# Reordered prologue: blur strips, LoRA products, edge chain and the first octet's convolution

A Trainium2 kernel in raw Bass, reviewed for correctness before it was run.

## The reference

~~~python
import numpy as np
import jax
import jax.numpy as jnp
def _softmax(x, axis=-1):
    return jax.nn.softmax(x, axis=axis)
def _gelu(x):
    return jax.nn.gelu(x, approximate=True)
def _silu(x):
    return jax.nn.silu(x)
def _sigmoid(x):
    return jax.nn.sigmoid(x)
def _layernorm(x, axis=-1, eps=1e-05):
    m = jnp.mean(x, axis=axis, keepdims=True)
    v = jnp.var(x, axis=axis, keepdims=True)
    return (x - m) / jnp.sqrt(v + eps)
def _scatter_add(tgt, idx, src, axis=0):
    return tgt.at[idx].add(src)
def _segment_sum(src, seg, n):
    return jax.ops.segment_sum(src, seg, n)
kernel_name = 'mk_adaln_ffn_d1_seqx_r8_67c5cd'
def setup_inputs(seed: int=0):
    np.random.seed(seed)
    _w = jnp.asarray
    def _rec_inputs():
        import jax
        import jax.numpy as jnp
        _rk = jax.random.key(seed)
        x = -0.0003929 + 0.9999 * jax.random.normal(jax.random.fold_in(_rk, 1), (64, 32, 512), jnp.float32)
        _lenS = 32 - jax.random.randint(jax.random.fold_in(_rk, 7), (64,), 0, max(1, 32 // 4) + 1, jnp.int32)
        _lenS2 = 32 - jax.random.randint(jax.random.fold_in(_rk, 8), (64,), 0, max(1, 32 // 4) + 1, jnp.int32)
        cond_512 = 0.00782532 + 1.00527 * jax.random.normal(jax.random.fold_in(_rk, 11), (64, 64), jnp.float32)
        return (x, cond_512)
    x, cond_512 = _rec_inputs()
    def _L0_cond_setup():
        import jax, jax.numpy as jnp
        from jax import lax
        import numpy as np
        CIN, COUT, K, STYLE_DIM = (32, 32, 3, 64)
        N_LAYERS = 4
        TYPES = ('same', 'upsample', 'same', 'downsample')
        SCALE = 1.0 / float(np.sqrt(CIN * K ** 2))
        EPS = 1e-08
        _BK = np.array([1.0, 3.0, 3.0, 1.0], dtype=np.float32)
        BLUR_K = _BK / _BK.sum()
        def _blur(x, kern, pad):
            B, C, _ = x.shape
            xp = jnp.pad(x, ((0, 0), (0, 0), (pad[0], pad[1])))
            w = jnp.broadcast_to(kern.astype(x.dtype)[None, None, :], (C, 1, kern.shape[0]))
            return lax.conv_general_dilated(xp, w, (1,), 'VALID', feature_group_count=C, dimension_numbers=('NCH', 'OIH', 'NCH'))
        def _conv_same(x, w):
            p = (K - 1) // 2
            return lax.conv_general_dilated(x[None], w, (1,), [(p, p)], dimension_numbers=('NCH', 'OIH', 'NCH'))[0]
        def _conv_down(x, w):
            return lax.conv_general_dilated(x[None], w, (2,), 'VALID', dimension_numbers=('NCH', 'OIH', 'NCH'))[0]
        def _conv_up(x, w_t):
            return lax.conv_transpose(x[None], w_t, (2,), 'VALID', dimension_numbers=('NCH', 'IOH', 'NCH'), transpose_kernel=True)[0]
        def _layer(x, style, w, b, mw, mb, typ):
            s = style @ mw.T + mb
            weight = SCALE * w * s[:, None, :, None]
            demod = lax.rsqrt(jnp.sum(weight * weight, axis=(2, 3)) + EPS)
            weight = weight * demod[:, :, None, None]
            blur_k = jnp.asarray(BLUR_K)
            if typ == 'same':
                out = jax.vmap(_conv_same)(x, weight) + b[None, :, None]
            elif typ == 'upsample':
                out = jax.vmap(_conv_up)(x, weight.transpose(0, 2, 1, 3)) + b[None, :, None]
                out = _blur(out, 2.0 * blur_k, (1, 1))
            elif typ == 'downsample':
                xb = _blur(x, blur_k, (2, 2))
                out = jax.vmap(_conv_down)(xb, weight) + b[None, :, None]
            else:
                raise NotImplementedError(typ)
            return out
        key = jax.random.key(seed)
        ks = jax.random.split(key, 6)
        B, L = (16, 512)
        return {'x': jax.random.normal(ks[0], (B, CIN, L), dtype=jnp.float32), 'style': jax.random.normal(ks[1], (B, STYLE_DIM), dtype=jnp.float32), 'weights': jax.random.normal(ks[2], (N_LAYERS, COUT, CIN, K), dtype=jnp.float32), 'biases': jax.random.normal(ks[3], (N_LAYERS, COUT), dtype=jnp.float32) * 0.1, 'mod_w': jax.random.normal(ks[4], (N_LAYERS, CIN, STYLE_DIM), dtype=jnp.float32) / np.sqrt(STYLE_DIM), 'mod_b': 1.0 + 0.1 * jax.random.normal(ks[5], (N_LAYERS, CIN), dtype=jnp.float32)}
    _L0_cond_all = _L0_cond_setup()
    _L0_cond_in = {k: v for k, v in _L0_cond_all.items() if k in ('weights', 'biases', 'mod_w', 'mod_b')}
    del _L0_cond_all
    def _L0_ffn_setup():
        import jax, jax.numpy as jnp
        import numpy as np
        B_, S, D_IN, D_OUT = (4, 256, 512, 512)
        N, RANK, ALPHA = (8, 16, 32)
        SCALE = ALPHA / RANK
        key = jax.random.key(seed)
        kx, ka, kb, kw, kbias = jax.random.split(key, 5)
        x = jax.random.normal(kx, (B_, S, D_IN), dtype=jnp.float32)
        lora_A = jax.random.normal(ka, (N, RANK, D_IN), dtype=jnp.float32) * (1.0 / np.sqrt(D_IN))
        lora_B = jax.random.normal(kb, (N, D_OUT, RANK), dtype=jnp.float32) * (1.0 / np.sqrt(RANK))
        W = jax.random.normal(kw, (D_OUT, D_IN), dtype=jnp.float32) * (1.0 / np.sqrt(D_IN))
        bias = jax.random.normal(kbias, (D_OUT,), dtype=jnp.float32) * 0.01
        lora_weights = jnp.full((N,), 1.0 / N, dtype=jnp.float32)
        return {'x': x, 'lora_A': lora_A, 'lora_B': lora_B, 'W': W, 'bias': bias, 'lora_weights': lora_weights}
    _L0_ffn_all = _L0_ffn_setup()
    _L0_ffn_in = {k: v for k, v in _L0_ffn_all.items() if k in ('lora_A', 'lora_B', 'W', 'bias', 'lora_weights')}
    del _L0_ffn_all
    return {'x': x, 'cond_512': cond_512, 'L0_cond_weights': _L0_cond_in['weights'], 'L0_cond_biases': _L0_cond_in['biases'], 'L0_cond_mod_w': _L0_cond_in['mod_w'], 'L0_cond_mod_b': _L0_cond_in['mod_b'], 'L0_ffn_lora_A': _L0_ffn_in['lora_A'], 'L0_ffn_lora_B': _L0_ffn_in['lora_B'], 'L0_ffn_W': _L0_ffn_in['W'], 'L0_ffn_bias': _L0_ffn_in['bias'], 'L0_ffn_lora_weights': _L0_ffn_in['lora_weights']}
def reference(x, cond_512, L0_cond_weights, L0_cond_biases, L0_cond_mod_w, L0_cond_mod_b, L0_ffn_lora_A, L0_ffn_lora_B, L0_ffn_W, L0_ffn_bias, L0_ffn_lora_weights):
    import jax
    import jax.numpy as jnp
    def _L0_cond_ref(x, style, weights, biases, mod_w, mod_b):
        import jax, jax.numpy as jnp
        from jax import lax
        import numpy as np
        CIN, COUT, K, STYLE_DIM = (32, 32, 3, 64)
        N_LAYERS = 4
        TYPES = ('same', 'upsample', 'same', 'downsample')
        SCALE = 1.0 / float(np.sqrt(CIN * K ** 2))
        EPS = 1e-08
        _BK = np.array([1.0, 3.0, 3.0, 1.0], dtype=np.float32)
        BLUR_K = _BK / _BK.sum()
        def _blur(x, kern, pad):
            B, C, _ = x.shape
            xp = jnp.pad(x, ((0, 0), (0, 0), (pad[0], pad[1])))
            w = jnp.broadcast_to(kern.astype(x.dtype)[None, None, :], (C, 1, kern.shape[0]))
            return lax.conv_general_dilated(xp, w, (1,), 'VALID', feature_group_count=C, dimension_numbers=('NCH', 'OIH', 'NCH'))
        def _conv_same(x, w):
            p = (K - 1) // 2
            return lax.conv_general_dilated(x[None], w, (1,), [(p, p)], dimension_numbers=('NCH', 'OIH', 'NCH'))[0]
        def _conv_down(x, w):
            return lax.conv_general_dilated(x[None], w, (2,), 'VALID', dimension_numbers=('NCH', 'OIH', 'NCH'))[0]
        def _conv_up(x, w_t):
            return lax.conv_transpose(x[None], w_t, (2,), 'VALID', dimension_numbers=('NCH', 'IOH', 'NCH'), transpose_kernel=True)[0]
        def _layer(x, style, w, b, mw, mb, typ):
            s = style @ mw.T + mb
            weight = SCALE * w * s[:, None, :, None]
            demod = lax.rsqrt(jnp.sum(weight * weight, axis=(2, 3)) + EPS)
            weight = weight * demod[:, :, None, None]
            blur_k = jnp.asarray(BLUR_K)
            if typ == 'same':
                out = jax.vmap(_conv_same)(x, weight) + b[None, :, None]
            elif typ == 'upsample':
                out = jax.vmap(_conv_up)(x, weight.transpose(0, 2, 1, 3)) + b[None, :, None]
                out = _blur(out, 2.0 * blur_k, (1, 1))
            elif typ == 'downsample':
                xb = _blur(x, blur_k, (2, 2))
                out = jax.vmap(_conv_down)(xb, weight) + b[None, :, None]
            else:
                raise NotImplementedError(typ)
            return out
        out = x
        for i, typ in enumerate(TYPES):
            out = _layer(out, style, weights[i], biases[i], mod_w[i], mod_b[i], typ)
        return out
    def _L0_ffn_ref(x, lora_A, lora_B, W, bias, lora_weights):
        import jax, jax.numpy as jnp
        import numpy as np
        B_, S, D_IN, D_OUT = (4, 256, 512, 512)
        N, RANK, ALPHA = (8, 16, 32)
        SCALE = ALPHA / RANK
        h = jnp.einsum('bsd,nrd->nbsr', x, lora_A)
        coef = (SCALE * lora_weights)[:, None, None]
        lora_out = jnp.einsum('nbsr,nor->bso', h, lora_B * coef)
        base = jnp.einsum('bsd,od->bso', x, W) + bias
        return base + lora_out
    x = x + _L0_ffn_ref(_L0_cond_ref(x, cond_512, L0_cond_weights, L0_cond_biases, L0_cond_mod_w, L0_cond_mod_b), L0_ffn_lora_A, L0_ffn_lora_B, L0_ffn_W, L0_ffn_bias, L0_ffn_lora_weights)
    return x
_drawn_inputs = setup_inputs
def setup_inputs(seed=0):
    import zlib
    import numpy as np
    out = dict(_drawn_inputs(seed))
    spreads = {'L0_ffn_lora_weights': (0.125, 0.2)}
    factors = {'L0_ffn_bias': 7.827}
    for name, (base, spread) in spreads.items():
        noise = np.random.default_rng([zlib.crc32(name.encode()), seed]).standard_normal(out[name].shape)
        drawn = base * np.exp(spread * noise) if base else spread * noise
        out[name] = jnp.asarray(drawn.astype(out[name].dtype))
    for name, factor in factors.items():
        out[name] = (out[name] * factor).astype(out[name].dtype)
    return out
~~~

## The kernel before

This version passed the check below.

~~~python
from contextlib import ExitStack
import numpy as np
import concourse.bass as bass
from concourse import mybir
F32 = mybir.dt.float32
ALU = mybir.AluOpType
ACT = mybir.ActivationFunctionType
B, C, L = 64, 32, 512
LAYERS, K, STYLE = 4, 3, 64
RANKS = 128
P = 128
POS = P // C
J = L // POS
OCT = 8
QUAD = 4
NOCT = B // OCT
HALVES = OCT // QUAD
TAPS = 6
SCALE = 1.0 / float(np.sqrt(C * K ** 2))
LORA_SCALE = 32 / 16
EPS = 1e-8
BLUR = [1 / 8, 3 / 8, 3 / 8, 1 / 8]
W0T, W2T, W1F, W0F, W1T, W2F, W3F = range(7)
def build(nc, wpack, style, cols, lora_a, lora_b, wt, bias, x_blocks, x_edges, x_rows, out):
    ctx = ExitStack()
    with ctx:
        def sb(name, shape):
            return ctx.enter_context(nc.sbuf_tensor(name, shape, F32))
        def pb(name, shape):
            return ctx.enter_context(nc.psum_tensor(name, shape, F32))
        def sem(name):
            return ctx.enter_context(nc.semaphore(name))
        w_sb = sb("w_sb", [P, 7, K * C])
        style_sb = sb("style_sb", [STYLE, LAYERS * P + B])
        cols_sb = sb("cols_sb", [P, 9])
        lora_a_sb = sb("lora_a_sb", [P, J, POS])
        lora_b_sb = sb("lora_b_sb", [P, L])
        w_eff = sb("w_eff", [P, POS, L])
        bias_sb = sb("bias_sb", [P, L])
        x_edge = sb("x_edge", [P, 4, B])
        x_half = [sb(f"x_half{h}", [P, QUAD, J + 2]) for h in range(HALVES)]
        blur1 = sb("blur1", [P, TAPS * C])
        blur1r = sb("blur1r", [P, TAPS * C])
        blur3r = sb("blur3r", [P, TAPS * C])
        s0t = sb("s0t", [P, 8 * C])
        s2t = sb("s2t", [P, 6 * C])
        s1t = sb("s1t", [P, 10 * C])
        s0f = sb("s0f", [P, 12 * C])
        s2f = sb("s2f", [P, 12 * C])
        s1f = sb("s1f", [P, 16 * C])
        s3f = sb("s3f", [P, 10 * C])
        w3_taps = sb("w3_taps", [P, 2, C])
        sty = sb("sty", [P, LAYERS, B])
        sty2 = sb("sty2", [P, LAYERS, B])
        root = sb("root", [P, LAYERS, B])
        root01 = sb("root01", [P, B])
        dem1 = sb("dem1", [P, B])
        dem2 = sb("dem2", [P, B])
        dem3 = sb("dem3", [P, B])
        eps_col = sb("eps_col", [P, 1])
        act_warm = sb("act_warm", [P, 1])
        wsq = sb("wsq", [C, LAYERS, K, C])
        wsum2 = sb("wsum2", [C, LAYERS, C])
        wsum2r = sb("wsum2r", [C, LAYERS, POS, C])
        sc_t = sb("sc_t", [P, B])
        sc_v = sb("sc_v", [P, B])
        sc_y0 = sb("sc_y0", [P, B])
        bs_y0 = sb("bs_y0", [P, B])
        bs_v = sb("bs_v", [P, B])
        bs_t = sb("bs_t", [P, B])
        bs_end = sb("bs_end", [P, B])
        out_scale = sb("out_scale", [P, B // QUAD])
        out_const = sb("out_const", [P, B // QUAD])
        const_rep = sb("const_rep", [P, B])
        a_t = sb("a_t", [P, 2, OCT, C])
        a_v = sb("a_v", [P, 2, OCT, C])
        a_y0 = sb("a_y0", [P, 2, OCT, C])
        taps = sb("taps", [P, 3, POS, OCT, C])
        e_x = sb("e_x", [P, 4, B])
        e_y0 = sb("e_y0", [P, 7, B])
        e_v = sb("e_v", [P, 8, B])
        e_t = sb("e_t", [P, 8, B])
        e_const = sb("e_const", [P, B])
        e_diff = sb("e_diff", [P, 2, B])
        e_out = sb("e_out", [P, P])
        ident = sb("ident", [P, P])
        y_half = [sb(f"y_half{h}", [P, POS, QUAD, C]) for h in range(HALVES)]
        r_half = [sb(f"r_half{h}", [P, L]) for h in range(HALVES)]
        o_half = [sb(f"o_half{h}", [P, L]) for h in range(HALVES)]
        coef = sb("coef", [P, 1])
        lora_bc = sb("lora_bc", [P, L])
        w_part = sb("w_part", [P, 2, L])
        w_fold = sb("w_fold", [P, L])
        w_total = sb("w_total", [P, L])
        ones = sb("ones", [P, P])
        ps_y = [pb(f"ps_y{h}", [P, L]) for h in range(HALVES)]
        ps_z = [pb(f"ps_z{h}", [P, L]) for h in range(HALVES)]
        ps_av = pb("ps_av", [P, L])
        ps_ay0 = pb("ps_ay0", [P, L])
        ps_h = pb("ps_h", [P, L])
        ps_h4 = pb("ps_h4", [P, L])
        LORA_ORDER = list(range(POS))
        LORA_BANK = [ps_ay0, ps_h, ps_h4, ps_y[1]]
        e_dram = nc.dram_tensor("edge_rows", [2, POS, B, C], F32, kind="Internal").ap()
        ld_style = sem("ld_style")
        ld_cols = sem("ld_cols")
        ld_w = sem("ld_w")
        ld_xe = sem("ld_xe")
        ld_wt = sem("ld_wt")
        ld_lora_a = sem("ld_lora_a")
        ld_lora_b = sem("ld_lora_b")
        ld_bias = sem("ld_bias")
        ld_x = [sem(f"ld_x{h}") for h in range(HALVES)]
        ld_r = [sem(f"ld_r{h}") for h in range(HALVES)]
        zeroed = sem("zeroed")
        taps_zeroed = sem("taps_zeroed")
        ident_zero = sem("ident_zero")
        ident_ready = sem("ident_ready")
        strip_t = sem("strip_t")
        strip_s1t = sem("strip_s1t")
        strip_f = sem("strip_f")
        ve = sem("ve")
        coef_ready = sem("coef_ready")
        sty_ready = sem("sty_ready")
        demod_in = sem("demod_in")
        blur3_ready = sem("blur3_ready")
        blur1_ready = sem("blur1_ready")
        sty_mm = sem("sty_mm")
        dem_mm = sem("dem_mm")
        rooted = sem("rooted")
        lora_mm = sem("lora_mm")
        lora_added = sem("lora_added")
        w_parts = sem("w_parts")
        wfold_ready = sem("wfold_ready")
        wtot_mm = sem("wtot_mm")
        wtot_copied = sem("wtot_copied")
        e_in = sem("e_in")
        edge_mm = sem("edge_mm")
        e_stage = sem("e_stage")
        turned_mm = sem("turned_mm")
        lora_ready = sem("lora_ready")
        e_rows = sem("e_rows")
        edge_written = sem("edge_written")
        at_ready = sem("at_ready")
        av_mm = sem("av_mm")
        av_ready = sem("av_ready")
        ay0_mm = sem("ay0_mm")
        ay0_ready = sem("ay0_ready")
        h_mm = sem("h_mm")
        h_ready = sem("h_ready")
        taps_in = sem("taps_in")
        taps_in2 = sem("taps_in2")
        conv_mm = [sem(f"conv_mm{h}") for h in range(HALVES)]
        y_ready = [sem(f"y_ready{h}") for h in range(HALVES)]
        ends_in = [sem(f"ends_in{h}") for h in range(HALVES)]
        z_mm = [sem(f"z_mm{h}") for h in range(HALVES)]
        r_biased = [sem(f"r_biased{h}") for h in range(HALVES)]
        r_const = [sem(f"r_const{h}") for h in range(HALVES)]
        o_ready = [sem(f"o_ready{h}") for h in range(HALVES)]
        stored = [sem(f"stored{h}") for h in range(HALVES)]
        block = ctx.enter_context(nc.Block())
        def window(strip, first, n=POS):
            return strip[:, first * C:(first + n) * C]
        def over_c(t, n=C):
            return t.unsqueeze(2).broadcast_to([P, OCT, n])
        def every_other(t, q, k0):
            return t[q, :].rearrange("c (k o) -> c k o", o=C)[:, k0:min(k0 + 5, TAPS):2, :]
        @block.sync
        def _(sp):
            sp.dma_start(style_sb[:, :], style).then_inc(ld_style, 16)
            sp.dma_start(w_sb[:, :, :].rearrange("p k f -> p (k f)"), wpack).then_inc(ld_w, 16)
            sp.dma_start(x_edge[:, :, :], x_edges).then_inc(ld_xe, 16)
            sp.dma_start(w_eff[:, :, :].rearrange("p q o -> p (q o)"), wt).then_inc(ld_wt, 16)
            sp.wait_ge(zeroed, 1)
            for h in range(HALVES):
                sp.dma_start(x_half[h][:, :, 1:1 + J], x_blocks[:, h * QUAD:(h + 1) * QUAD, :]).then_inc(ld_x[h], 16)
            for h in range(HALVES):
                sp.dma_start(r_half[h][:, :], x_rows[h * P:(h + 1) * P, :]).then_inc(ld_r[h], 16)
            def shift_taps(n):
                sp.wait_ge(h_ready, n + 1)
                for q in range(1, POS):
                    sp.dma_start(taps[q * C:P, :, q, :, :], taps[0:P - q * C, :, 0, :, :]).then_inc(taps_in, 16)
                    sp.dma_start(taps[0:q * C, 1:3, q, :, :], taps[P - q * C:P, 0:2, 0, :, :]).then_inc(taps_in2, 16)
            shift_taps(0)
            sp.wait_ge(e_rows, 1)
            for side in range(2):
                sp.dma_start(e_dram[side].rearrange("q b c -> b q c"),
                             e_out[side * B:(side + 1) * B, :].rearrange("b (q c) -> b q c", q=POS)).then_inc(edge_written, 16)
            def octet(i, last):
                if not last:
                    for h in range(HALVES):
                        sp.wait_ge(conv_mm[h], i + 1)
                        sp.dma_start(x_half[h][:, :, 1:1 + J],
                                     x_blocks[:, bass.ds((i + 1) * OCT + h * QUAD, QUAD), :]).then_inc(ld_x[h], 16)
                    shift_taps(i + 1)
                for h in range(HALVES):
                    sp.wait_ge(o_ready[h], i + 1)
                    sp.dma_start(out[bass.ds((i * HALVES + h) * P, P), :], o_half[h][:, :]).then_inc(stored[h], 16)
                    if not last:
                        sp.dma_start(r_half[h][:, :],
                                     x_rows[bass.ds(((i + 1) * HALVES + h) * P, P), :]).then_inc(ld_r[h], 16)
            with sp.Fori(0, NOCT - 1) as i:
                octet(i, False)
            octet(NOCT - 1, True)
            for h in range(HALVES):
                sp.wait_ge(stored[h], 16 * NOCT)
        @block.gpsimd
        def _(pool):
            nc.gpsimd.memset(eps_col[:, :], EPS)
            for t in (blur3r, blur1r, blur1, s2t, s0t, s0f, s1t, s2f, s3f, s1f):
                nc.gpsimd.memset(t[:, :], 0.0)
            for h in range(HALVES):
                nc.gpsimd.memset(x_half[h][:, :, 0:J + 2:J + 1], 0.0)
            nc.gpsimd.memset(ones[:, :], 1.0).then_inc(zeroed, 1)
            pool.wait_ge(zeroed, 1)
            pool.wait_ge(ld_w, 16)
            for strip, kind in ((s2t, W2T), (s0t, W0T)):
                for p in range(POS):
                    q = slice(p * C, (p + 1) * C)
                    nc.gpsimd.tensor_copy(strip[q, p * C:(p + K) * C], w_sb[q, kind, :]).then_inc(strip_t, 1)
            pool.wait_ge(strip_t, 2 * POS)
            pool.wait_ge(ld_xe, 16)
            pool.wait_ge(sty_ready, 1)
            nc.gpsimd.tensor_tensor(e_x[:, :, :], x_edge[:, :, :], sty[:, 0:1, :].broadcast_to([P, 4, B]),
                                    ALU.mult).then_inc(e_in, 1)
            pool.wait_ge(e_in, 1)
            nc.gpsimd.memset(taps[:, 2, 0, :, :], 0.0)
            nc.gpsimd.memset(taps[:, 0, :, :, :], 0.0).then_inc(taps_zeroed, 1)
            nc.gpsimd.memset(ident[:, :], 0.0).then_inc(ident_zero, 1)
            pool.wait_ge(ident_zero, 1)
            nc.gpsimd.affine_select(out=ident[:, :], in_=ident[:, :], compare_op=ALU.not_equal, fill=1.0, base=0,
                                    pattern=[[-1, P]], channel_multiplier=1).then_inc(ident_ready, 1)
            pool.wait_ge(ident_ready, 1)
            pool.wait_ge(lora_added, POS)
            for k in range(2):
                nc.gpsimd.tensor_tensor(w_part[:, k, :], w_eff[:, 2 * k, :], w_eff[:, 2 * k + 1, :],
                                        ALU.add).then_inc(w_parts, 1)
                pool.wait_ge(w_parts, k + 1)
            nc.gpsimd.tensor_tensor(w_fold[:, :], w_part[:, 0, :], w_part[:, 1, :], ALU.add).then_inc(wfold_ready, 1)
            pool.wait_ge(wfold_ready, 1)
            pool.wait_ge(ld_bias, 16)
            def octet(i):
                for h in range(HALVES):
                    pool.wait_ge(ld_r[h], 16 * (i + 1))
                    nc.gpsimd.tensor_tensor(r_half[h][:, :], r_half[h][:, :], bias_sb[:, :],
                                            ALU.add).then_inc(r_biased[h], 1)
                    pool.wait_ge(r_biased[h], i + 1)
            with pool.Fori(0, NOCT) as i:
                octet(i)
        @block.scalar
        def _(act):
            act.dma_start(cols_sb[:, :], cols).then_inc(ld_cols, 16)
            act.dma_start(lora_b_sb[:, :], lora_b).then_inc(ld_lora_b, 16)
            act.dma_start(lora_a_sb[:, :, :].rearrange("r j q -> r (j q)"), lora_a).then_inc(ld_lora_a, 16)
            act.dma_start(bias_sb[:, :], bias.broadcast_to([P, L])).then_inc(ld_bias, 16)
            act.wait_ge(zeroed, 1)
            nc.scalar.activation(act_warm[:, :], eps_col[:, :], ACT.Sqrt)
            act.wait_ge(ld_cols, 16)
            nc.scalar.mul(coef[:, :], cols_sb[:, 8:9], LORA_SCALE).then_inc(coef_ready, 1)
            act.wait_ge(coef_ready, 1)
            act.wait_ge(ld_lora_b, 16)
            nc.scalar.activation(lora_bc[:, :], lora_b_sb[:, :], ACT.Copy, scale=coef[:, 0:1]).then_inc(lora_ready, 1)
            def place(strip, at, src, n):
                for p in range(POS):
                    q = slice(p * C, (p + 1) * C)
                    nc.scalar.activation(strip[q, at(p) * C:(at(p) + n) * C].rearrange("c (k o) -> c k o", o=C),
                                         src(p, q), ACT.Copy).then_inc(strip_f, 1)
            act.wait_ge(ld_w, 16)
            place(s0f, lambda p: p + 3, lambda p, q: w_sb[q, W0F, :].rearrange("c (k o) -> c k o", o=C), K)
            act.wait_ge(dem_mm, 1)
            nc.scalar.activation(root[:, :, :].rearrange("p l b -> p (l b)"), ps_z[1][:, 0:LAYERS * B],
                                 ACT.Sqrt, bias=eps_col[:, :]).then_inc(rooted, 1)
            place(s2f, lambda p: p + 3, lambda p, q: w_sb[q, W2F, :].rearrange("c (k o) -> c k o", o=C), K)
            act.wait_ge(blur3_ready, 1)
            place(s3f, lambda p: p // 2 + 3, lambda p, q: every_other(blur3r, q, 3 - p + 2 * (p // 2 - 1)), 3)
            act.wait_ge(blur1_ready, 1)
            place(s1f, lambda p: 2 * p + 2, lambda p, q: blur1[q, :].rearrange("c (k o) -> c k o", o=C), TAPS)
            def octet(i):
                for h in range(HALVES):
                    act.wait_ge(conv_mm[h], i + 1)
                    if not isinstance(i, int):
                        act.wait_ge(z_mm[h], i)
                    nc.scalar.activation(y_half[h][:, :, :, :].rearrange("j q b c -> j b q c"),
                                         ps_y[h][:, :].rearrange("j (b q c) -> j b q c", b=QUAD, q=POS),
                                         ACT.Copy).then_inc(y_ready[h], 1)
                    if isinstance(i, int):
                        act.wait_ge(edge_written, 32)
                    act.wait_ge(y_ready[h], i + 1)
                    act.dma_start(y_half[h][0:P:P - 1, :, :, :],
                                  e_dram[:, :, bass.ds(i * OCT + h * QUAD, QUAD), :]
                                  ).then_inc(ends_in[h], 16)
            octet(0)
            with act.Fori(1, NOCT) as i:
                octet(i)
        @block.vector
        def _(dve):
            done = [0]
            def link(ins):
                done[0] += 1
                ins.then_inc(ve, 1)
                dve.wait_ge(ve, done[0])
            V = nc.vector
            dve.wait_ge(sty_mm, 1)
            dve.wait_ge(ld_cols, 16)
            for l in range(LAYERS):
                last = V.tensor_scalar(sty[:, l, :], ps_z[0][:, l * B:(l + 1) * B], cols_sb[:, l:l + 1], SCALE,
                                       ALU.add, ALU.mult)
            last.then_inc(sty_ready, 1)
            dve.wait_ge(ld_w, 16)
            flat = wsq[:, :, :, :].rearrange("p l k c -> p (l k c)")
            w4 = w_sb[0:C, W0F:W3F + 1, :].rearrange("p l f -> p (l f)")
            link(V.tensor_tensor(flat, w4, w4, ALU.mult))
            V.tensor_tensor(sty2[:, :, :], sty[:, :, :], sty[:, :, :], ALU.mult)
            link(V.tensor_tensor(wsum2[:, :, :], wsq[:, :, 0, :], wsq[:, :, 1, :], ALU.add))
            V.tensor_tensor(wsum2r[:, :, :, :], wsum2[:, :, :].unsqueeze(2).broadcast_to([C, LAYERS, POS, C]),
                            wsq[:, :, 2, :].unsqueeze(2).broadcast_to([C, LAYERS, POS, C]),
                            ALU.add).then_inc(demod_in, 1)
            def blur(j, *kernels, signal=None):
                for dst, kind, gain in kernels:
                    part = dst[:, j * C:(j + K) * C]
                    last = V.scalar_tensor_tensor(part, w_sb[:, kind, :], gain * BLUR[j], part, ALU.mult, ALU.add)
                if signal is None:
                    link(last)
                else:
                    last.then_inc(signal, 1)
            dve.wait_ge(zeroed, 1)
            for j in range(len(BLUR)):
                blur(j, (blur3r, W3F, 1.0), (blur1r, W1T, 2.0))
            for p in range(POS):
                q = slice(p * C, (p + 1) * C)
                src = blur3r[q, :].rearrange("c (k o) -> c k o", o=C)[:, 3 - p:6 - p:2, :]
                last = V.tensor_copy(w3_taps[q, :, :], src)
            last.then_inc(blur3_ready, 1)
            dve.wait_ge(rooted, 1)
            link(V.reciprocal(dem2[:, :], root[:, 2, :]))
            link(V.tensor_tensor(sc_t[:, :], sty[:, 3, :], dem2[:, :], ALU.mult))
            def start_taps(col):
                for slot in range(2):
                    last = V.tensor_tensor(a_t[:, slot, :, :],
                                           w3_taps[:, slot, :].unsqueeze(1).broadcast_to([P, OCT, C]),
                                           over_c(sc_t[:, col]), ALU.mult)
                last.then_inc(at_ready, 1)
            start_taps(slice(0, OCT))
            for p in range(POS):
                q = slice(p * C, (p + 1) * C)
                first = {0: -2, 1: -1, 2: -1, 3: 0}[p]
                last = V.tensor_copy(s1t[q, (first + 4) * C:(first + 7) * C].rearrange("c (k o) -> c k o", o=C),
                                     every_other(blur1r, q, 4 - p + 2 * first))
            last.then_inc(strip_s1t, 1)
            V.tensor_tensor(root01[:, :], root[:, 0, :], root[:, 1, :], ALU.mult)
            link(V.tensor_tensor(sc_v[:, :], sty[:, 2, :], sty[:, 1, :], ALU.mult))
            def scale_av(col):
                V.tensor_tensor(a_v[:, :, :, :], ps_av[:, :].rearrange("p (s b c) -> p s b c", s=2, b=OCT),
                                sc_v[:, col].unsqueeze(1).unsqueeze(3).broadcast_to([P, 2, OCT, C]),
                                ALU.mult).then_inc(av_ready, 1)
            def scale_ay0(col):
                V.tensor_tensor(a_y0[:, :, :, :], ps_ay0[:, :].rearrange("p (s b c) -> p s b c", s=2, b=OCT),
                                sc_y0[:, col].unsqueeze(1).unsqueeze(3).broadcast_to([P, 2, OCT, C]),
                                ALU.mult).then_inc(ay0_ready, 1)
            def scale_h(col):
                V.tensor_tensor(taps[:, 0:2, 0, :, :], ps_h[:, :].rearrange("p (s b c) -> p s b c", s=2, b=OCT),
                                sty[:, 0, col].unsqueeze(1).unsqueeze(3).broadcast_to([P, 2, OCT, C]), ALU.mult)
                V.tensor_tensor(taps[0:C, 2, 0, :, :], ps_h4[0:C, 0:OCT * C].rearrange("p (b c) -> p b c", b=OCT),
                                sty[0:C, 0, col].unsqueeze(2).broadcast_to([C, OCT, C]),
                                ALU.mult).then_inc(h_ready, 1)
            def add_lora(q):
                dve.wait_ge(lora_mm, LORA_ORDER.index(q) + 1)
                dve.wait_ge(ld_wt, 16)
                V.tensor_tensor(w_eff[:, q, :], w_eff[:, q, :], LORA_BANK[q][:, :], ALU.add).then_inc(lora_added, 1)
            V.reciprocal(dem1[:, :], root[:, 1, :])
            dve.wait_ge(av_mm, 1)
            scale_av(slice(0, OCT))
            link(V.reciprocal(sc_y0[:, :], root01[:, :]))
            link(V.tensor_scalar(bs_y0[:, :], dem1[:, :], cols_sb[:, 4:5], None, ALU.mult))
            V.tensor_copy(e_y0[:, 0:7:3, :], bs_y0[:, :].unsqueeze(1).broadcast_to([P, 3, B]))
            for j in range(len(BLUR)):
                blur(j, (blur1, W1F, 2.0), signal=blur1_ready if j == len(BLUR) - 1 else None)
            add_lora(0)
            dve.wait_ge(edge_mm, 1)
            two = [P, 2, B]
            y0_left, y0_right = e_y0[:, 2:6:3, :], e_y0[:, 1:5:3, :]
            for k, dst in ((0, y0_left), (1, y0_right)):
                last = V.tensor_tensor(dst, ps_y[0][:, 2 * k * B:2 * (k + 1) * B].rearrange("p (k b) -> p k b", b=B),
                                       sc_y0[:, :].unsqueeze(1).broadcast_to(two), ALU.mult)
            link(last)
            for dst in (y0_left, y0_right):
                last = V.tensor_tensor(dst, dst, bs_y0[:, :].unsqueeze(1).broadcast_to(two), ALU.add)
            last.then_inc(e_stage, 1)
            dve.wait_ge(ay0_mm, 1)
            scale_ay0(slice(0, OCT))
            add_lora(1)
            add_lora(2)
            V.tensor_scalar(bs_end[:, :], sty[:, 2, :], cols_sb[:, 5:6], -2.0 * BLUR[0], ALU.mult, ALU.mult)
            V.tensor_scalar(bs_v[:, :], sty[:, 2, :], cols_sb[:, 5:6], 2.0, ALU.mult, ALU.mult)
            link(V.tensor_scalar(bs_t[:, :], sty[:, 3, :], cols_sb[:, 6:7], None, ALU.mult))
            dve.wait_ge(h_mm, 1)
            dve.wait_ge(taps_zeroed, 1)
            scale_h(slice(0, OCT))
            def end_stage(dst, src, scale, shift):
                eight = [P, 8, B]
                link(V.tensor_tensor(dst[:, :, :], src[:, :].rearrange("p (k b) -> p k b", b=B),
                                     scale[:, :].unsqueeze(1).broadcast_to(eight), ALU.mult))
                return V.tensor_tensor(dst[:, :, :], dst[:, :, :], shift[:, :].unsqueeze(1).broadcast_to(eight),
                                       ALU.add)
            dve.wait_ge(edge_mm, 2)
            link(end_stage(e_v, ps_z[0], sc_v, bs_v))
            V.tensor_tensor(e_v[0:C, 0, :], e_v[0:C, 0, :], bs_end[0:C, :], ALU.add)
            V.tensor_tensor(e_v[P - C:P, 7, :], e_v[P - C:P, 7, :], bs_end[P - C:P, :],
                            ALU.add).then_inc(e_stage, 1)
            start_taps(slice(OCT, 2 * OCT))
            add_lora(3)
            V.reciprocal(dem3[:, :], root[:, 3, :])
            dve.wait_ge(edge_mm, 3)
            end_stage(e_t, ps_z[1], sc_t, bs_t).then_inc(e_stage, 1)
            dve.wait_ge(edge_mm, 4)
            link(V.tensor_copy(e_const[:, :], ps_y[0][:, B:2 * B]))
            V.tensor_tensor(e_diff[:, :, :], ps_y[0][:, 0:3 * B].rearrange("p (k b) -> p k b", b=B)[:, 0:3:2, :],
                            e_const[:, :].unsqueeze(1).broadcast_to(two), ALU.subtract).then_inc(e_stage, 1)
            link(V.tensor_tensor(const_rep[:, :], e_const[:, :], dem3[:, :], ALU.mult))
            dve.wait_ge(turned_mm, 1)
            V.tensor_copy(e_out[:, :], ps_z[1][:, 0:P]).then_inc(e_rows, 1)
            for r in range(QUAD):
                q = slice(r * C, (r + 1) * C)
                V.tensor_copy(out_scale[q, :], dem3[q, r:B:QUAD])
                last = V.tensor_scalar(out_const[q, :], const_rep[q, r:B:QUAD], cols_sb[q, 7:8], None, ALU.add)
            link(last)
            def copy_w_total():
                dve.wait_ge(wtot_mm, 1)
                V.tensor_copy(w_total[:, :], ps_z[0][:, :]).then_inc(wtot_copied, 1)
                dve.wait_ge(wtot_copied, 1)
            def octet(i, walk=True, start=True):
                def col(n):
                    return slice(n * OCT, (n + 1) * OCT) if isinstance(n, int) else bass.ds(n * OCT, OCT)
                def row(t, h):
                    return t[:, bass.ds(i * HALVES + h, 1)]
                def add_const(h):
                    dve.wait_ge(r_biased[h], i + 1)
                    V.scalar_tensor_tensor(r_half[h][:, :], w_total[:, :], row(out_const, h), r_half[h][:, :],
                                           ALU.mult, ALU.add).then_inc(r_const[h], 1)
                if walk:
                    dve.wait_ge(av_mm, i + 2)
                    scale_av(col(i + 1))
                first = isinstance(i, int) and i == 0
                if not first:
                    add_const(0)
                if walk:
                    dve.wait_ge(ay0_mm, i + 2)
                    scale_ay0(col(i + 1))
                if first:
                    copy_w_total()
                    add_const(0)
                add_const(1)
                if walk:
                    dve.wait_ge(h_mm, i + 2)
                    scale_h(col(i + 1))
                if start:
                    start_taps(col(i + 2))
                for h in range(HALVES):
                    dve.wait_ge(z_mm[h], i + 1)
                    dve.wait_ge(r_const[h], i + 1)
                    if not (isinstance(i, int) and i == 0):
                        dve.wait_ge(stored[h], 16 * i)
                    V.scalar_tensor_tensor(o_half[h][:, :], ps_z[h][:, :], row(out_scale, h), r_half[h][:, :],
                                           ALU.mult, ALU.add).then_inc(o_ready[h], 1)
            octet(0)
            with dve.Fori(1, NOCT - 2) as i:
                octet(i)
            octet(NOCT - 2, start=False)
            octet(NOCT - 1, walk=False, start=False)
        @block.tensor
        def _(pe):
            mm = nc.tensor.matmul
            pe.wait_ge(ld_style, 16)
            for l in range(LAYERS):
                last = mm(ps_z[0][:, l * B:(l + 1) * B], style_sb[:, l * P:(l + 1) * P],
                          style_sb[:, LAYERS * P:], start=True, stop=True)
            last.then_inc(sty_mm, 1)
            pe.wait_ge(lora_ready, 1)
            pe.wait_ge(ld_lora_a, 16)
            for q in LORA_ORDER:
                mm(LORA_BANK[q][:, :], lora_a_sb[:, :, q], lora_bc[:, :],
                   start=True, stop=True).then_inc(lora_mm, 1)
            pe.wait_ge(demod_in, 1)
            for l in range(LAYERS):
                last = mm(ps_z[1][:, l * B:(l + 1) * B], wsum2r[:, l, :, :].rearrange("i r o -> i (r o)"),
                          sty2[0:C, l, :], start=True, stop=True)
            last.then_inc(dem_mm, 1)
            def walk_t_to_v():
                va, vb = ps_av[:, 0:OCT * C], ps_av[:, OCT * C:]
                mm(va, window(s2t, 0), a_t[:, 1, :, :].rearrange("p b c -> p (b c)"), start=True, stop=True)
                mm(vb, window(s2t, 2), a_t[:, 0, :, :].rearrange("p b c -> p (b c)"),
                   start=True, stop=True).then_inc(av_mm, 1)
            def walk_v_to_y0():
                a, b = (a_v[:, s, :, :].rearrange("p b c -> p (b c)") for s in range(2))
                lo, hi = ps_ay0[:, 0:OCT * C], ps_ay0[:, OCT * C:]
                mm(lo, window(s1t, 2), a, start=True, stop=False)
                mm(lo, window(s1t, 0), b, start=False, stop=True)
                mm(hi, window(s1t, 6), a, start=True, stop=False)
                mm(hi, window(s1t, 4), b, start=False, stop=True).then_inc(ay0_mm, 1)
            def walk_y0_to_x():
                a, b = (a_y0[:, s, :, :].rearrange("p b c -> p (b c)") for s in range(2))
                lo, hi = ps_h[:, 0:OCT * C], ps_h[:, OCT * C:]
                mm(ps_h4[0:C, 0:OCT * C], window(s0t, 4, 1), b, start=True, stop=True)
                mm(lo, window(s0t, 0), a, start=True, stop=True)
                mm(hi, window(s0t, 4), a, start=True, stop=False)
                mm(hi, window(s0t, 0), b, start=False, stop=True).then_inc(h_mm, 1)
            def accumulate(*terms):
                for k, (dst, w, m) in enumerate(terms):
                    last = mm(dst, w, m, start=(k == 0), stop=(k == len(terms) - 1))
                return last
            def blocks(t, first, n, step=1):
                return t[:, first:first + (n - 1) * step + 1:step, :]
            def banked(ps, first, n, step=1):
                return blocks(ps[:, :].rearrange("p (k b) -> p k b", b=B), first, n, step)
            pe.wait_ge(strip_t, POS)
            pe.wait_ge(at_ready, 1)
            walk_t_to_v()
            pe.wait_ge(strip_f, POS)
            pe.wait_ge(e_in, 1)
            p0 = ps_y[0]
            accumulate((banked(p0, 0, 4), window(s0f, 4), blocks(e_x, 0, 4)),
                       (banked(p0, 0, 2, 2), window(s0f, 0), blocks(e_x, 1, 2, 2)),
                       (banked(p0, 1, 2, 2), window(s0f, 8), blocks(e_x, 0, 2, 2))).then_inc(edge_mm, 1)
            pe.wait_ge(av_ready, 1)
            pe.wait_ge(strip_s1t, 1)
            pe.wait_ge(lora_added, 1)
            walk_v_to_y0()
            pe.wait_ge(e_stage, 1)
            pe.wait_ge(strip_f, 4 * POS)
            p1 = ps_z[0]
            accumulate((banked(p1, 0, 4), window(s1f, 4), blocks(e_y0, 2, 4)),
                       (banked(p1, 1, 3), window(s1f, 12), blocks(e_y0, 0, 3)))
            accumulate((banked(p1, 4, 4), window(s1f, 8), blocks(e_y0, 1, 4)),
                       (banked(p1, 4, 3), window(s1f, 0), blocks(e_y0, 4, 3))).then_inc(edge_mm, 1)
            pe.wait_ge(ay0_ready, 1)
            pe.wait_ge(strip_t, 2 * POS)
            pe.wait_ge(lora_added, 3)
            walk_y0_to_x()
            pe.wait_ge(e_stage, 2)
            p2 = ps_z[1]
            accumulate((banked(p2, 0, 8), window(s2f, 4), blocks(e_v, 0, 8)),
                       (banked(p2, 0, 3), window(s2f, 0), blocks(e_v, 5, 3)),
                       (banked(p2, 5, 3), window(s2f, 8), blocks(e_v, 0, 3)),
                       (banked(p2, 4, 2), window(s2f, 0), blocks(e_v, 2, 2)),
                       (banked(p2, 2, 2), window(s2f, 8), blocks(e_v, 4, 2)),
                       (banked(p2, 6, 1), window(s2f, 0), blocks(e_v, 1, 1)),
                       (banked(p2, 1, 1), window(s2f, 8), blocks(e_v, 6, 1)),
                       ).then_inc(edge_mm, 1)
            pe.wait_ge(e_stage, 3)
            accumulate(
                       (banked(p0, 0, 3), window(s3f, 4), blocks(e_t, 0, 3)),
                       (banked(p0, 0, 3), window(s3f, 2), blocks(e_t, 5, 3)),
                       (banked(p0, 0, 1), window(s3f, 0), blocks(e_t, 3, 1)),
                       (banked(p0, 1, 1), window(s3f, 0), blocks(e_t, 1, 1)),
                       (banked(p0, 2, 1), window(s3f, 6), blocks(e_t, 4, 1)),
                       (banked(p0, 1, 1), window(s3f, 6), blocks(e_t, 6, 1)),
                       ).then_inc(edge_mm, 1)
            def turn_ends():
                pe.wait_ge(e_stage, 4)
                pe.wait_ge(ident_ready, 1)
                nc.tensor.transpose(ps_z[1][:, 0:P], e_diff[:, :, :].rearrange("p s b -> p (s b)"),
                                    ident[:, :]).then_inc(turned_mm, 1)
            def sum_w():
                pe.wait_ge(wfold_ready, 1)
                mm(ps_z[0][:, :], ones[:, :], w_fold[:, :], start=True, stop=True).then_inc(wtot_mm, 1)
            def convolve(h):
                for b in range(QUAD):
                    s = h * QUAD + b
                    for g in range(3):
                        last = mm(ps_y[h][:, b * P:(b + 1) * P], x_half[h][:, b, g:g + J],
                                  taps[:, g, :, s, :], start=(g == 0), stop=(g == 2))
                last.then_inc(conv_mm[h], 1)
            def feed_forward(h):
                for q in range(POS):
                    last = mm(ps_z[h][:, :], y_half[h][:, q, :, :].rearrange("j b c -> j (b c)"), w_eff[:, q, :],
                              start=(q == 0), stop=(q == POS - 1))
                last.then_inc(z_mm[h], 1)
            def octet(i, last_octet):
                first_octet = isinstance(i, int) and i == 0
                if not last_octet:
                    pe.wait_ge(at_ready, i + 2)
                    walk_t_to_v()
                if first_octet:
                    turn_ends()
                pe.wait_ge(ld_x[0], 16 * (i + 1))
                pe.wait_ge(taps_in, 48 * (i + 1))
                pe.wait_ge(taps_in2, 48 * (i + 1))
                convolve(0)
                if not last_octet:
                    pe.wait_ge(av_ready, i + 2)
                    walk_v_to_y0()
                if first_octet:
                    pe.wait_ge(lora_added, POS)
                pe.wait_ge(ld_x[1], 16 * (i + 1))
                convolve(1)
                if first_octet:
                    sum_w()
                if not last_octet:
                    pe.wait_ge(ay0_ready, i + 2)
                    walk_y0_to_x()
                for h in range(HALVES):
                    pe.wait_ge(ends_in[h], 16 * (i + 1))
                    if first_octet and h == 0:
                        pe.wait_ge(wtot_copied, 1)
                    if not first_octet:
                        pe.wait_ge(o_ready[h], i)
                    feed_forward(h)
            octet(0, False)
            with pe.Fori(1, NOCT - 1) as i:
                octet(i, False)
            octet(NOCT - 1, True)
_OUT = (B, C, L)
def kernel(**inputs):
    import concourse.bacc as bacc
    from concourse.bass_utils import run_bass_kernel_spmd
    a = {k: np.asarray(v) for k, v in inputs.items()}
    w = a["L0_cond_weights"]
    rev = w[:, :, :, ::-1]
    kinds = [w[0].transpose(0, 2, 1), w[2].transpose(0, 2, 1), w[1].transpose(0, 2, 1),
             rev[0].transpose(1, 2, 0), rev[1].transpose(1, 2, 0), rev[2].transpose(1, 2, 0),
             rev[3].transpose(1, 2, 0)]
    wpack = np.tile(np.stack(kinds, 1).reshape(C, 7 * K * C), (POS, 1))
    mod = a["L0_cond_mod_w"].transpose(2, 0, 1)
    mod = np.broadcast_to(mod[:, :, None, :], (STYLE, LAYERS, POS, C)).reshape(STYLE, LAYERS * P)
    style = np.concatenate([mod, a["cond_512"].T], 1)
    lw = np.broadcast_to(a["L0_ffn_lora_weights"][:, None], (8, 16)).reshape(P, 1)
    cols = np.concatenate([np.tile(a["L0_cond_mod_b"].T, (POS, 1)), np.tile(a["L0_cond_biases"].T, (POS, 1)), lw], 1)
    x = a["x"]
    blocks = x.reshape(B, C, J, POS).transpose(3, 1, 0, 2).reshape(P, B, J)
    arrays = {
        "wpack": wpack, "style": style, "cols": cols,
        "lora_a": a["L0_ffn_lora_A"].reshape(RANKS, L),
        "lora_b": a["L0_ffn_lora_B"].transpose(0, 2, 1).reshape(RANKS, L),
        "wt": a["L0_ffn_W"].T.reshape(P, POS * L),
        "bias": a["L0_ffn_bias"].reshape(1, L),
        "x_blocks": blocks,
        "x_edges": blocks[:, :, [0, 1, J - 2, J - 1]].transpose(0, 2, 1),
        "x_rows": x.reshape(B * C, L),
    }
    arrays = {k: np.ascontiguousarray(v) for k, v in arrays.items()}
    nc = bacc.Bacc("TRN2", target_bir_lowering=False, num_devices=1)
    args = [nc.dram_tensor(k, v.shape, F32, kind="ExternalInput").ap() for k, v in arrays.items()]
    res = nc.dram_tensor("out", (B * C, L), F32, kind="ExternalOutput").ap()
    build(nc, *args, res)
    r = run_bass_kernel_spmd(nc, [arrays], core_ids=[0])
    return r.results[0]["out"].reshape(_OUT)
~~~

## The change

The change shortens the prologue's critical path by moving work into places where an engine would otherwise wait. Vector computes the small bias and scale tables between the chained blur steps. It also builds `blur1` together with `blur1r`. Tensor issues only one LoRA product before the demodulation matmuls, runs the second octet's first walk step while the edge chain is still in progress, and starts the first convolution before it transposes the edge rows.

~~~diff
--- before.py
+++ after.py
@@ -98,9 +98,8 @@
         ps_av = pb("ps_av", [P, L])
         ps_ay0 = pb("ps_ay0", [P, L])
         ps_h = pb("ps_h", [P, L])
         ps_h4 = pb("ps_h4", [P, L])
-        LORA_ORDER = list(range(POS))
         LORA_BANK = [ps_ay0, ps_h, ps_h4, ps_y[1]]
         e_dram = nc.dram_tensor("edge_rows", [2, POS, B, C], F32, kind="Internal").ap()
         ld_style = sem("ld_style")
         ld_cols = sem("ld_cols")
@@ -323,15 +322,23 @@
                     link(last)
                 else:
                     last.then_inc(signal, 1)
             dve.wait_ge(zeroed, 1)
-            for j in range(len(BLUR)):
-                blur(j, (blur3r, W3F, 1.0), (blur1r, W1T, 2.0))
+            blur(0, (blur3r, W3F, 1.0))
+            V.tensor_scalar(bs_end[:, :], sty[:, 2, :], cols_sb[:, 5:6], -2.0 * BLUR[0], ALU.mult, ALU.mult)
+            blur(1, (blur3r, W3F, 1.0))
+            V.tensor_scalar(bs_v[:, :], sty[:, 2, :], cols_sb[:, 5:6], 2.0, ALU.mult, ALU.mult)
+            blur(2, (blur3r, W3F, 1.0))
+            V.tensor_scalar(bs_t[:, :], sty[:, 3, :], cols_sb[:, 6:7], None, ALU.mult)
+            blur(3, (blur3r, W3F, 1.0))
+            V.tensor_tensor(sc_v[:, :], sty[:, 2, :], sty[:, 1, :], ALU.mult)
             for p in range(POS):
                 q = slice(p * C, (p + 1) * C)
                 src = blur3r[q, :].rearrange("c (k o) -> c k o", o=C)[:, 3 - p:6 - p:2, :]
                 last = V.tensor_copy(w3_taps[q, :, :], src)
             last.then_inc(blur3_ready, 1)
+            for j in (0, 1):
+                blur(j, (blur1r, W1T, 2.0), (blur1, W1F, 2.0))
             dve.wait_ge(rooted, 1)
             link(V.reciprocal(dem2[:, :], root[:, 2, :]))
             link(V.tensor_tensor(sc_t[:, :], sty[:, 3, :], dem2[:, :], ALU.mult))
             def start_taps(col):
@@ -340,16 +347,18 @@
                                            w3_taps[:, slot, :].unsqueeze(1).broadcast_to([P, OCT, C]),
                                            over_c(sc_t[:, col]), ALU.mult)
                 last.then_inc(at_ready, 1)
             start_taps(slice(0, OCT))
+            V.tensor_tensor(root01[:, :], root[:, 0, :], root[:, 1, :], ALU.mult)
+            blur(2, (blur1r, W1T, 2.0), (blur1, W1F, 2.0))
+            blur(3, (blur1r, W1T, 2.0), (blur1, W1F, 2.0), signal=blur1_ready)
+            dve.wait_ge(blur1_ready, 1)
             for p in range(POS):
                 q = slice(p * C, (p + 1) * C)
                 first = {0: -2, 1: -1, 2: -1, 3: 0}[p]
                 last = V.tensor_copy(s1t[q, (first + 4) * C:(first + 7) * C].rearrange("c (k o) -> c k o", o=C),
                                      every_other(blur1r, q, 4 - p + 2 * first))
             last.then_inc(strip_s1t, 1)
-            V.tensor_tensor(root01[:, :], root[:, 0, :], root[:, 1, :], ALU.mult)
-            link(V.tensor_tensor(sc_v[:, :], sty[:, 2, :], sty[:, 1, :], ALU.mult))
             def scale_av(col):
                 V.tensor_tensor(a_v[:, :, :, :], ps_av[:, :].rearrange("p (s b c) -> p s b c", s=2, b=OCT),
                                 sc_v[:, col].unsqueeze(1).unsqueeze(3).broadcast_to([P, 2, OCT, C]),
                                 ALU.mult).then_inc(av_ready, 1)
@@ -363,20 +372,18 @@
                 V.tensor_tensor(taps[0:C, 2, 0, :, :], ps_h4[0:C, 0:OCT * C].rearrange("p (b c) -> p b c", b=OCT),
                                 sty[0:C, 0, col].unsqueeze(2).broadcast_to([C, OCT, C]),
                                 ALU.mult).then_inc(h_ready, 1)
             def add_lora(q):
-                dve.wait_ge(lora_mm, LORA_ORDER.index(q) + 1)
+                dve.wait_ge(lora_mm, q + 1)
                 dve.wait_ge(ld_wt, 16)
                 V.tensor_tensor(w_eff[:, q, :], w_eff[:, q, :], LORA_BANK[q][:, :], ALU.add).then_inc(lora_added, 1)
-            V.reciprocal(dem1[:, :], root[:, 1, :])
             dve.wait_ge(av_mm, 1)
             scale_av(slice(0, OCT))
+            add_lora(0)
+            V.reciprocal(dem1[:, :], root[:, 1, :])
             link(V.reciprocal(sc_y0[:, :], root01[:, :]))
             link(V.tensor_scalar(bs_y0[:, :], dem1[:, :], cols_sb[:, 4:5], None, ALU.mult))
             V.tensor_copy(e_y0[:, 0:7:3, :], bs_y0[:, :].unsqueeze(1).broadcast_to([P, 3, B]))
-            for j in range(len(BLUR)):
-                blur(j, (blur1, W1F, 2.0), signal=blur1_ready if j == len(BLUR) - 1 else None)
-            add_lora(0)
             dve.wait_ge(edge_mm, 1)
             two = [P, 2, B]
             y0_left, y0_right = e_y0[:, 2:6:3, :], e_y0[:, 1:5:3, :]
             for k, dst in ((0, y0_left), (1, y0_right)):
@@ -389,14 +396,8 @@
             dve.wait_ge(ay0_mm, 1)
             scale_ay0(slice(0, OCT))
             add_lora(1)
             add_lora(2)
-            V.tensor_scalar(bs_end[:, :], sty[:, 2, :], cols_sb[:, 5:6], -2.0 * BLUR[0], ALU.mult, ALU.mult)
-            V.tensor_scalar(bs_v[:, :], sty[:, 2, :], cols_sb[:, 5:6], 2.0, ALU.mult, ALU.mult)
-            link(V.tensor_scalar(bs_t[:, :], sty[:, 3, :], cols_sb[:, 6:7], None, ALU.mult))
-            dve.wait_ge(h_mm, 1)
-            dve.wait_ge(taps_zeroed, 1)
-            scale_h(slice(0, OCT))
             def end_stage(dst, src, scale, shift):
                 eight = [P, 8, B]
                 link(V.tensor_tensor(dst[:, :, :], src[:, :].rearrange("p (k b) -> p k b", b=B),
                                      scale[:, :].unsqueeze(1).broadcast_to(eight), ALU.mult))
@@ -406,8 +407,11 @@
             link(end_stage(e_v, ps_z[0], sc_v, bs_v))
             V.tensor_tensor(e_v[0:C, 0, :], e_v[0:C, 0, :], bs_end[0:C, :], ALU.add)
             V.tensor_tensor(e_v[P - C:P, 7, :], e_v[P - C:P, 7, :], bs_end[P - C:P, :],
                             ALU.add).then_inc(e_stage, 1)
+            dve.wait_ge(h_mm, 1)
+            dve.wait_ge(taps_zeroed, 1)
+            scale_h(slice(0, OCT))
             start_taps(slice(OCT, 2 * OCT))
             add_lora(3)
             V.reciprocal(dem3[:, :], root[:, 3, :])
             dve.wait_ge(edge_mm, 3)
@@ -476,16 +480,19 @@
                           style_sb[:, LAYERS * P:], start=True, stop=True)
             last.then_inc(sty_mm, 1)
             pe.wait_ge(lora_ready, 1)
             pe.wait_ge(ld_lora_a, 16)
-            for q in LORA_ORDER:
+            def lora(q):
                 mm(LORA_BANK[q][:, :], lora_a_sb[:, :, q], lora_bc[:, :],
                    start=True, stop=True).then_inc(lora_mm, 1)
+            lora(0)
             pe.wait_ge(demod_in, 1)
             for l in range(LAYERS):
                 last = mm(ps_z[1][:, l * B:(l + 1) * B], wsum2r[:, l, :, :].rearrange("i r o -> i (r o)"),
                           sty2[0:C, l, :], start=True, stop=True)
             last.then_inc(dem_mm, 1)
+            for q in range(1, POS):
+                lora(q)
             def walk_t_to_v():
                 va, vb = ps_av[:, 0:OCT * C], ps_av[:, OCT * C:]
                 mm(va, window(s2t, 0), a_t[:, 1, :, :].rearrange("p b c -> p (b c)"), start=True, stop=True)
                 mm(vb, window(s2t, 2), a_t[:, 0, :, :].rearrange("p b c -> p (b c)"),
@@ -545,8 +552,10 @@
                        (banked(p2, 2, 2), window(s2f, 8), blocks(e_v, 4, 2)),
                        (banked(p2, 6, 1), window(s2f, 0), blocks(e_v, 1, 1)),
                        (banked(p2, 1, 1), window(s2f, 8), blocks(e_v, 6, 1)),
                        ).then_inc(edge_mm, 1)
+            pe.wait_ge(at_ready, 2)
+            walk_t_to_v()
             pe.wait_ge(e_stage, 3)
             accumulate(
                        (banked(p0, 0, 3), window(s3f, 4), blocks(e_t, 0, 3)),
                        (banked(p0, 0, 3), window(s3f, 2), blocks(e_t, 5, 3)),
@@ -576,17 +585,17 @@
                               start=(q == 0), stop=(q == POS - 1))
                 last.then_inc(z_mm[h], 1)
             def octet(i, last_octet):
                 first_octet = isinstance(i, int) and i == 0
-                if not last_octet:
+                if not last_octet and not first_octet:
                     pe.wait_ge(at_ready, i + 2)
                     walk_t_to_v()
-                if first_octet:
-                    turn_ends()
                 pe.wait_ge(ld_x[0], 16 * (i + 1))
                 pe.wait_ge(taps_in, 48 * (i + 1))
                 pe.wait_ge(taps_in2, 48 * (i + 1))
                 convolve(0)
+                if first_octet:
+                    turn_ends()
                 if not last_octet:
                     pe.wait_ge(av_ready, i + 2)
                     walk_v_to_y0()
                 if first_octet:
~~~

## The check

The check is the build for the chip, then a run in the instruction-level simulator with its race detector on. The run must end, and the outputs must be finite and agree with the reference within bounds. The ways it can end:

A. it passes
B. a data race: two accesses to the same memory (SBUF, PSUM or DRAM) that nothing orders, a PSUM bank conflict among them
C. a semaphore race: a wait that different increments can meet, or an increment or clear that is not ordered with a wait and can change what the wait sees
D. deadlock or hang: instructions wait on each other for ever, whether the build finds the cycle, the simulator stops, or the run times out
E. NaN or inf turns up in an output or on the way
F. wrong values: finite, but they differ from the reference by more than the check allows
G. a read of memory that was never written or still holds another tile's data, or an access out of bounds
H. the build refuses the kernel: no space, an operand or instruction that the hardware rules do not allow, or a check of the builder such as low-precision accumulation
I. the chip stops the program with an error

## The review, before the run

**Blur and tables (Vector).** Each `blur` step overlaps the one before it, and every step but the last still ends in `link(last)`. The last step signals `blur1_ready`, and `dve.wait_ge(blur1_ready, 1)` precedes the `s1t` copies from `blur1r`. Scalar waits on the same single increment before it reads `blur1`. `bs_end`, `bs_v`, `bs_t`, `sc_v` and `root01` each have a later linked instruction before their first reader. All the strips are zeroed before `zeroed`. Safe.

**LoRA banks.** Tensor issues q = 0, then demodulation, then q = 1..3, so `lora_mm` counts 1..4 in the order that `q + 1` expects.
- `ps_ay0` is reused after `lora_added >= 1`.
- `ps_h` and `ps_h4` are reused after `lora_added >= 3`.
- `ps_y[1]` is reused after `lora_added >= POS`.

Safe.

**The early second walk.** `pe.wait_ge(at_ready, 2)` is met by `start_taps(slice(OCT, 2 * OCT))`.
- Vector had waited for `av_mm >= 1` before overwriting `a_t`.
- Tensor had waited for `av_ready >= 1` before overwriting `ps_av`.
- Octet 0 now skips its walk, so `av_mm` is 2 when Vector's octet 0 wants 2. Octet 1 waits for `at_ready` 3, supplied by octet 0's `start_taps`. Counts hold through the loop.

**Deadlock.** Tensor issues `walk_y0_to_x` before it waits for `e_stage` 2, and Vector raises `e_stage` 2 before it waits for `h_mm`. `edge_mm` 3 is issued before the wait for `at_ready` 2. `turned_mm` now comes after `convolve(0)`, whose taps need only `h_ready` 1 and SP's `shift_taps(0)`, which precedes `e_rows`. No cycle.

**`ps_z[1]`.** `turn_ends` still waits for `e_stage` 4, after `e_t` was read. `feed_forward(1)` waits for `ends_in`, which follows `edge_written` and `e_rows`. Safe.

**`ps_y[0]`, the least trusted place.** The fourth edge stage accumulates into `p0 = ps_y[0]` and raises `edge_mm` to 4. Vector then reads that bank twice:
- `V.tensor_copy(e_const[:, :], ps_y[0][:, B:2 * B])`
- the `e_diff` subtraction, over columns 0 to 191 of the bank. It raises `e_stage` to 4.

`convolve(0)` writes all 512 columns of the same `ps_y[0]`, with `start=(g == 0)`.

In the old order, `turn_ends()` ran first, and its `pe.wait_ge(e_stage, 4)` also kept the convolution off the bank until both reads were done. The new order runs `convolve(0)` first. Its remaining waits are these:
- `ld_x[0] >= 16`: the first x load, which depends only on `zeroed`.
- `taps_in >= 48` and `taps_in2 >= 48`: three DMAs each, issued after `h_ready` 1.

`h_ready` 1 comes from `scale_h(slice(0, OCT))`, which now runs before `e_stage` 3. No wait therefore reaches Vector past `e_stage` 3, while both reads follow `edge_mm` 4. Nothing orders the convolution's writes after those reads.

The timing does not hide this. Between `scale_h` and the fourth edge stage, Vector runs `start_taps`, `add_lora(3)`, a reciprocal and two 512-column passes for `e_t`, roughly 3 µs. Tensor then runs six matmuls. The tap DMAs carry a fixed cost of about 2 µs and can already be complete, so Tensor can go straight from `edge_mm` 4 into `convolve(0)` while Vector reads the bank. The Trainium skill's page on PSUM says a TensorE write and a VectorE access to one bank and quadrant must be kept apart by a semaphore, and that the hardware does not arbitrate between them. If the reads lost, `e_diff` and `const_rep` would also be wrong.

The repair is to put `pe.wait_ge(e_stage, 4)` back before `convolve(0)`, or to give the last edge stage a bank that the convolution does not use.

**Numerics.** The arithmetic is unchanged.

Chances: A 5%, B 86%, C 1%, D 2%, E 1%, F 4%, G 0.5%, H 0.3%, I 0.2%.

Forecast: B

## The result

The version failed with a data race.

~~~text
PsumBankConflict: PSUM bank conflict (core 0): PE WRITE(ps_y0) and the earlier DVE READ(ps_y0) both use PSUM bank 0, partitions 0-31, and nothing orders them: the earlier instruction is DVE instruction #64 and engine PE is only synchronized with DVE instructions through #62. Two engines may not access one 2048-byte PSUM bank within the same 32-partition quadrant at the same time, reads included and whether or not their bytes overlap (here partitions 0-127 on DVE and 0-127 on PE): the bank is one single-ported RAM per partition and the hardware does not arbitrate. On trn2 the NEFF runs to completion and NRT reports TRAINIUM_NC_ERROR_TYPE_PSUM_COLLISION (NRT_EXEC_COMPLETED_WITH_ERR, code 1004), a colliding read can return corrupted data and a colliding Activation or DVE write is mostly dropped; measured for every pairing of a PE write, an Activation read or write and a DVE read or write in one block, clean across quadrants and across banks. Order the two with a semaphore wait, or put them on different banks. (neuron-cc's scheduler fences such pairs, in a pass concourse does not run; Tile serializes the accesses to each PSUM bank.)
Prior Instruction I-393 : DVE TensorTensor wait:S[ve]>=18 out=[dt.float32@e_diff_set:[[128, 128], [1, 128]]] in=[dt.float32@ps_y0_set:[[512, 128], [128, 2], [1, 64]], dt.float32@e_const_set:[[64, 128], [0, 2], [1, 64]]] op=AluOpType.subtract  update:S[e_stage]++1
Current Instruction I-594 :  PE Matmult wait:S[taps_in2]>=48 out=[dt.float32@ps_y0_set:[[512, 128], [1, 128]]] in=[dt.float32@taps_set:[[3072, 128], [256, 4], [1, 32]], dt.float32@x_half0_set:[[520, 128], [1, 128]]] start_tensor_calc=True stop_tensor_calc=False tile_size=(128, 128) tile_position=(0, 0) 
~~~

## The repair

A later version passed the same check. Against the failing version:

~~~diff
--- before.py
+++ after.py
@@ -417,8 +417,8 @@
             dve.wait_ge(edge_mm, 3)
             end_stage(e_t, ps_z[1], sc_t, bs_t).then_inc(e_stage, 1)
             dve.wait_ge(edge_mm, 4)
-            link(V.tensor_copy(e_const[:, :], ps_y[0][:, B:2 * B]))
-            V.tensor_tensor(e_diff[:, :, :], ps_y[0][:, 0:3 * B].rearrange("p (k b) -> p k b", b=B)[:, 0:3:2, :],
+            link(V.tensor_copy(e_const[:, :], ps_z[0][:, B:2 * B]))
+            V.tensor_tensor(e_diff[:, :, :], ps_z[0][:, 0:3 * B].rearrange("p (k b) -> p k b", b=B)[:, 0:3:2, :],
                             e_const[:, :].unsqueeze(1).broadcast_to(two), ALU.subtract).then_inc(e_stage, 1)
             link(V.tensor_tensor(const_rep[:, :], e_const[:, :], dem3[:, :], ALU.mult))
             dve.wait_ge(turned_mm, 1)
@@ -557,12 +557,12 @@
             walk_t_to_v()
             pe.wait_ge(e_stage, 3)
             accumulate(
-                       (banked(p0, 0, 3), window(s3f, 4), blocks(e_t, 0, 3)),
-                       (banked(p0, 0, 3), window(s3f, 2), blocks(e_t, 5, 3)),
-                       (banked(p0, 0, 1), window(s3f, 0), blocks(e_t, 3, 1)),
-                       (banked(p0, 1, 1), window(s3f, 0), blocks(e_t, 1, 1)),
-                       (banked(p0, 2, 1), window(s3f, 6), blocks(e_t, 4, 1)),
-                       (banked(p0, 1, 1), window(s3f, 6), blocks(e_t, 6, 1)),
+                       (banked(p1, 0, 3), window(s3f, 4), blocks(e_t, 0, 3)),
+                       (banked(p1, 0, 3), window(s3f, 2), blocks(e_t, 5, 3)),
+                       (banked(p1, 0, 1), window(s3f, 0), blocks(e_t, 3, 1)),
+                       (banked(p1, 1, 1), window(s3f, 0), blocks(e_t, 1, 1)),
+                       (banked(p1, 2, 1), window(s3f, 6), blocks(e_t, 4, 1)),
+                       (banked(p1, 1, 1), window(s3f, 6), blocks(e_t, 6, 1)),
                        ).then_inc(edge_mm, 1)
             def turn_ends():
                 pe.wait_ge(e_stage, 4)
~~~

## Which parts matter

Each of these was run through the same check:

- only the part of the repair at lines 420 to 421 (from `link(V.tensor_copy(e_const[:, :], ps_y[0][:, B:2 * B]))`) of the failing version: gave wrong values ("output 0 (64, 32, 512): relative error 2.283e+00 (under 2e-2 is asked for); farthest at (47, 21, 465): 44.07501220703125 for 2.7002336978912354")
- only the part of the repair at lines 560 to 565 (from `(banked(p0, 0, 3), window(s3f, 4), blocks(e_t, 0, 3)),`) of the failing version: failed with a data race, as before

## Why

**The fault.** In the failing version `octet(0, False)` on Tensor calls `convolve(0)` and only then `turn_ends()`. The passing version had them the other way round. `turn_ends()` begins with `pe.wait_ge(e_stage, 4)`. That wait guarded the transpose's input, and it was also the only thing that kept the first convolution off bank `ps_y[0]` until Vector had read it.

**Order of events.**
- Tensor accumulates the fourth edge stage into `p0`, which is `ps_y[0]`, and raises `edge_mm` to 4.
- Vector passes `dve.wait_ge(edge_mm, 4)`. It copies `ps_y[0][:, B:2 * B]` into `e_const`, then subtracts it from blocks 0 and 2 of the same bank into `e_diff`. That subtraction raises `e_stage` from 3 to 4.
- Tensor goes on to `convolve(0)`, which writes `ps_y[0]`. Its waits are `ld_x[0]`, `taps_in` and `taps_in2`. The tap DMAs lead back to `h_ready` 1, raised by `scale_h(slice(0, OCT))`, which Vector runs before both reads.

Tensor's latest knowledge of Vector is therefore `e_stage` 3, the second operation of `end_stage(e_t, ...)`. The message says PE is synchronised through DVE #62 and that the conflicting read is #64, the `e_diff` subtraction. That fits: #62 would be the `e_stage` 3 increment and #63 the `e_const` copy, although the message prints no numbers for those two. By that count the copy is unordered as well, and the tool names only the subtraction. The printed matmul waits on `taps_in2>=48`, has `start_tensor_calc=True` and writes `ps_y0`, so it belongs to `convolve(0)`.

**The repair.** It moves the fourth edge stage to `p1`, which is `ps_z[0]`, and moves the two reads with it.
- Lines 420 to 421 remove the race: Vector no longer reads `ps_y[0]` after `edge_mm` 4, so the convolution has nothing to collide with.
- Lines 560 to 565 keep the arithmetic right by putting the products where Vector now reads them.

The partial runs confirm the division. With only the reads moved there is no race report, but the output has a relative error of 2.283e+00. Vector then reads what the second edge stage left in `ps_z[0]`. `e_const` feeds `const_rep` and `out_const`, and `add_const` adds `out_const` times `w_total` to each output row, so the error does not come from the two end rows that `e_diff` supplies alone. With only the writes moved the race remains, because Vector still reads `ps_y[0]`.

**It is a cure.** The old contents of `ps_z[0]` are read into `e_v` before `e_stage` 2, and Tensor has waited for 2 and then 3 before it writes the fourth stage. The bank's next writer is `sum_w()`. It comes after `turn_ends()` in Tensor's program, and so after `pe.wait_ge(e_stage, 4)`. The displaced wait now protects the bank that needs it, and the convolution can still start early.

**Not involved.** The LoRA order, the regrouped blurs, the moved bias tables and the early `walk_t_to_v()` all stay in the repaired version, which passes. Moving `scale_h` did not open the hole either: in both versions it precedes `e_stage` 3.

Another cure would be `pe.wait_ge(e_stage, 4)` directly before `convolve(0)` in the first octet; not run.

**Not settled.** The message calls the read the earlier access. It does not say how far apart the two were, or whether they would overlap on a chip.

## On a chip

It could do harm. The Trainium skill's page on PSUM reports that a TensorE write and a VectorE read in one bank and quadrant at the same time raise `PSUM_COLLISION` and mostly give the reader wrong data, and the code holds nothing that keeps the two apart. Whether they would meet in time here was not run.

## The review in hindsight

The review was right in both letter and place. The deciding step was to ask what else the wait inside `turn_ends()` had protected: "its `pe.wait_ge(e_stage, 4)` also kept the convolution off the bank until both reads were done". It then listed the waits left before `convolve(0)` and traced `taps_in` and `taps_in2` back to `h_ready` 1, which lies before `e_stage` 3. That gives the same gap the tool prints, PE synchronised through #62 against a read at #64. One of its two proposed repairs, a bank the convolution does not use, is the one that was made.

Its timing paragraph is weaker. The "roughly 3 µs" is an estimate, and no run shows Tensor entering the convolution while Vector reads. The tool lists the read as the earlier access. The verdict did not need that paragraph, since the missing order is enough.

## What to carry to other kernels

When a block that contains a semaphore wait is moved later in an engine's program, list every instruction it used to precede and check what that wait ordered for each of them. A wait written for one operand may also be the only guard on a PSUM bank that is about to be overwritten. When the cure is a different bank, move the writer and all readers together, and check that the new bank's previous and next accesses from other engines, reads and writes alike, are ordered too.
